# A change to a kernel

A Trainium2 kernel in Tile. Each change is traced through the code before it is run; then its result is given, and at the end why.

## The inputs

From the reference program:

~~~python
kernel_name = 'mk_gnn_preln_d2_gnn_r8_d3d61d'
~~~

The reference program's inputs, by name, type and shape:

~~~text
x: float32 [1250, 1024]
src: int32 [20000]
dst: int32 [20000]
edge_weight: float32 [20000]
L0_gnn_wenc: float32 [500, 1024]
L0_gnn_benc: float32 [500]
L0_gnn_wdec: float32 [1024, 500]
L0_gnn_bdec: float32 [1024]
L0_gnn_conv_weight: float32 [500, 500]
L0_gnn_lin_weight: float32 [500, 500]
L1_gnn_W: float32 [1024, 1024]
L1_gnn_b: float32 [1024]
~~~

## The kernel

This version passes the check below. Parts that the changes do not touch are left out, as marked.

~~~python
from contextlib import ExitStack
import concourse.bass as bass
import concourse.tile as tile
from concourse import mybir
from concourse.masks import make_identity
from concourse._compat import with_exitstack
F32 = mybir.dt.float32
FR = mybir.dt.float32r
F16 = mybir.dt.float16
BF16 = mybir.dt.bfloat16
I32 = mybir.dt.int32
AF = mybir.ActivationFunctionType
OP = mybir.AluOpType
AX = mybir.AxisListType
P = 128
EPS = 1e-5
MAGIC = 1.5 * 2.0**23
# ... lines 18 to 23 stand in the diff
    tc: tile.TileContext,
    x: bass.AP,
    src: bass.AP,
    dst: bass.AP,
    edge_weight: bass.AP,
    wencT: bass.AP,
    benc: bass.AP,
    wdecT: bass.AP,
    bdec: bass.AP,
    conv: bass.AP,
    linT: bass.AP,
# ... lines 35 to 37 left out
):
    nc = tc.nc
    N, D = x.shape
    E = src.shape[0]
    EMB = conv.shape[0]
    T = 125
    NT = N // T
    KD = D // P
    EC = EMB // T
    CH = 2 * T
    NCH = N // CH
    HALF = D // 2
    GS = 5
    NG = N // GS
    NB = NG // T
    GRAN = 8
    WIN = P
    NW = (E - WIN) // GRAN + 1
# ... lines 56 to 62 stand in the diff
    dram = ctx.enter_context(tc.tile_pool(name="dram", bufs=1, space=bass.MemoryType.DRAM))
    ps_acc = ctx.enter_context(tc.tile_pool(name="ps_acc", bufs=4, space=bass.MemoryType.PSUM))
    ps_t = ctx.enter_context(tc.tile_pool(name="ps_t", bufs=2, space=bass.MemoryType.PSUM))
    ps_oh = ctx.enter_context(tc.tile_pool(name="ps_oh", bufs=2, space=bass.MemoryType.PSUM))
    class Slots:
        def __init__(self, tag, n):
            self.tag = tag
            self.free = list(range(n))
            self.of = {}
        def tile(self, shape, dtype, name):
            i = self.free.pop(0)
            t = mem.tile(shape, dtype, tag=f"{self.tag}{i}", name=name)
            self.of[name] = i
            return t
        def give(self, *names):
            for name in names:
                self.free.append(self.of.pop(name))
    big = Slots("big", N_BIG)
    mid = Slots("mid", N_MID)
    win = dram.tile([NW, 3, WIN], F32, name="win")
    x1_d = dram.tile([NT, P, D], F32, name="x1_d")
    c_d = dram.tile([NT, P, N], BF16, name="c_d")
# ... lines 85 to 89 left out
        if m < n:
            nc.sync.dma_start(dst_[m:], src_[m:])
    wenc = []
    wenc_v = wencT.rearrange("(k p) e -> p k e", p=P)
    xs = {}
    def rows(a, t):
        return a[: min(P, N - t * T)]
# ... lines 97 to 102 stand in the diff
    for j, f in enumerate(wencf):
        nc.sync.dma_start(f, wenc_v[:, 2 * j : 2 * j + 2, :])
# ... lines 105 to 118 stand in the diff
    nc.scalar.activation(table, half_neg[:, 0:1], AF.Sigmoid)
    idle = const.tile([P, 512], BF16, name="idle")
    nc.vector.memset(idle, 0.0)
    warm = ps_oh.tile([P, 512], F32, tag="poh", name="warm")
    for _ in range(WARM):
        nc.tensor.matmul(warm, idle[:, :P], idle, start=True, stop=True)
    ident = const.tile([P, P], F32, name="ident")
    make_identity(nc, ident)
    ident_b = const.tile([P, P], BF16, name="ident_b")
    nc.vector.tensor_copy(ident_b, ident)
    ones_b = const.tile([P, 1], BF16, name="ones_b")
    nc.vector.memset(ones_b, 1.0)
    ones_f = const.tile([P, 1], F32, name="ones_f")
    nc.vector.memset(ones_f, 1.0)
    ints = mid.tile([P, 512], I32, "ints")
    nc.gpsimd.iota(ints[:, :NG], pattern=[[GS, NG]], base=0, channel_multiplier=0)
    thr = const.tile([P, NG], F16, name="thr")
    nc.vector.tensor_copy(thr, ints[:, :NG])
    nc.gpsimd.iota(ints[:, NG : NG + P], pattern=[[1, P]], base=0, channel_multiplier=0)
    cols = const.tile([P, P], BF16, name="cols")
    nc.vector.tensor_copy(cols, ints[:, NG : NG + P])
    nc.gpsimd.iota(
        ints[:T, NG + P : NG + P + NB], pattern=[[GS * T, NB]], base=0, channel_multiplier=GS
    )
    base_f = const.tile([T, NB], F32, name="base_f")
    nc.vector.tensor_copy(base_f, ints[:T, NG + P : NG + P + NB])
    mid.give("ints")
    def stats(xt, mv):
# ... lines 147 to 150 left out
    def root(mv, rs):
        ve = small.tile([T, 1], F32, name="ve")
        nc.vector.tensor_scalar_add(ve, mv[:, 1:2], EPS)
        nc.gpsimd.tensor_tensor(rs[:, 0:1], ve, half_neg[:T, 0:1], op=OP.pow)
    def shift(mv, rs):
        nc.vector.scalar_tensor_tensor(
            rs[:, 1:2], mv[:, 0:1], -1.0, rs[:, 0:1], op0=OP.mult, op1=OP.mult
        )
    def relu(to, xt, rs):
        nc.scalar.activation(to, xt, AF.Relu, bias=rs[:, 1:2], scale=rs[:, 0:1])
    def half_transposed(t, q, pool=ps_t, tag="pt"):
        hi, lo = hn[t // 2]
        at = slice(t % 2 * T, (t % 2 + 1) * T)
        p = pool.tile([P, 512], F32, tag=tag, name="pt")[:, : 4 * T].rearrange("p (k n) -> p k n", k=4)
        for k in range(4):
            kk = 4 * q + k
            nc.tensor.transpose(p[:, k, :], xs[t][:T, kk * P : (kk + 1) * P], ident[:T, :T])
        ks = slice(4 * q, 4 * q + 4)
        nc.scalar.copy(hi[:, ks, at], p)
        nc.vector.tensor_sub(lo[:, ks, at], p, hi[:, ks, at])
    hn = {}
    def begin_chunk(c):
        hn[c] = tuple(big.tile([P, KD, CH], FR, f"hn{s}{c}") for s in "hl")
    norms = {}
    def row_stats(t):
        norms[t] = tuple(small.tile([T, 2], F32, name=n) for n in ("mv", "rs"))
        stats(xs[t], norms[t][0])
        root(*norms[t])
    def normed(t):
        shift(*norms[t])
        relu(xs[t][:T], xs[t][:T], norms[t][1])
# ... lines 182 to 223 stand in the diff
                smp[:, h * nj : (h + 1) * nj].unsqueeze(2).to_broadcast([T, nj, NG // 2, 2]),
# ... lines 225 to 234 stand in the diff
        ps = ps_t.tile([P, 512], F32, tag="pt", name="pstart")
        for b in range(NB):
            for j in range(half):
                nc.tensor.matmul(
                    ps[:T, b : b + 1], c[:, j, b * T : (b + 1) * T], ones_b[:T],
                    start=(j == 0), stop=(j == half - 1),
                )
        big.give("cmp0", "cmp1")
        sf = const.tile([T, NB], F32, name="sf")
        row = const.tile([T, NB], I32, name="row")
        nc.vector.tensor_scalar(sf, ps[:T, :NB], -1.0, 0.0, op0=OP.add, op1=OP.max)
        nc.vector.tensor_scalar(row, sf, float(NW - 1), None, op0=OP.min)
        edges["row"] = row
    def edge_gather():
        row = edges["row"]
        ed = big.tile([T, NB, 3, WIN], F32, "ed")
        for b in range(NB):
            nc.gpsimd.indirect_dma_start(
                out=ed[:, b].rearrange("p f e -> p (f e)"), out_offset=None,
                in_=win.rearrange("r f e -> r (f e)"),
                in_offset=bass.IndirectOffsetOnAxis(ap=row[:, b : b + 1], axis=0),
            )
# ... lines 257 to 289 stand in the diff
        eb = const.tile([P, NG, 2], BF16, name="eb")
        ed4 = mid.tile([P, NG * 8], BF16, "ed4")
        ek = ed4[:, : NG * 2].rearrange("p (g z) -> p g z", z=2)
        ew = ed4[:, NG * 2 :].rearrange("p (g q z) -> p g q z", q=3, z=2)
        for b in range(NB):
            p = ps_t.tile([P, 5, T + 1], BF16, tag="pt", name=f"pe{b}")
            for f in range(5):
                nc.tensor.transpose(p[:, f, :T], f5[:, b, f, :], ident_b[:T, :T])
            gs = slice(b * T, (b + 1) * T)
            nc.vector.tensor_copy(eb[:, gs], p[:, 0, :T].unsqueeze(2).to_broadcast([P, T, 2]))
            nc.vector.tensor_copy(ek[:, gs], p[:, 1, :T].unsqueeze(2).to_broadcast([P, T, 2]))
            for q in range(3):
                nc.vector.tensor_copy(
                    ew[:, gs, q], p[:, 2 + q, :T].unsqueeze(2).to_broadcast([P, T, 2])
                )
        edges.update(eb=eb, ek=ek, ew=ew)
        mid.give("f5")
    def edge_count():
        hp = ps_t.tile([P, 4, T], F32, tag="pt", name="hp")
        nc.tensor.matmul(hp[:1, 0, 0:1], edges["hits"], ones_f[:T], start=True, stop=True)
        hit_i = const.tile([1, 1], I32, name="hit_i")
        nc.vector.tensor_copy(hit_i, hp[:1, 0, 0:1])
        edges["hit"] = hit_i
    A = {}
    C = {}
    degp = const.tile([T, NT, NT], F32, name="degp")
    M = GS * NT
    STEPS = CH // (PB * GS)
    built = []
    def one_hots(n):
        gs = slice(n * PB, (n + 1) * PB)
        eb, ek, ew = edges["eb"], edges["ek"], edges["ew"]
        t = mid.tile([P, PB * (P + 4 * M)], BF16, f"oh{n}")
        bo = t[:, : PB * P].rearrange("p (g b) -> p g b", g=PB)
        mv = t[:, PB * P :].rearrange("p (g q m) -> p g q m", g=PB, q=4)
        nc.vector.tensor_tensor(
            pairs(bo), pairs(cols).unsqueeze(1).to_broadcast([P, PB, P // 2, 2]),
            eb[:, gs].unsqueeze(2).to_broadcast([P, PB, P // 2, 2]), op=OP.is_equal,
        )
        nc.vector.tensor_tensor(
            pairs(mv[:, :, 0, :]), pairs(cols[:, :M]).unsqueeze(1).to_broadcast([P, PB, M // 2, 2]),
            ek[:, gs].unsqueeze(2).to_broadcast([P, PB, M // 2, 2]), op=OP.is_equal,
        )
        nc.vector.tensor_tensor(
            pairs(mv[:, :, 1:4, :]),
            pairs(mv[:, :, 0, :]).unsqueeze(2).to_broadcast([P, PB, 3, M // 2, 2]),
            ew[:, gs].unsqueeze(3).to_broadcast([P, PB, 3, M // 2, 2]), op=OP.mult,
        )
        built.append((n, bo, mv))
    def adjacency():
        n, bo, mv = built.pop(0)
        c, i = divmod(n, STEPS)
        if i == 0:
            A[c] = [big.tile([T, 2, m, CH], FR, f"A{c}_{q}") for q, (_, m) in enumerate(APARTS)]
        p = ps_oh.tile([P, 512], F32, tag="poh", name="poh")[:, : PB * 2 * M].rearrange(
            "p (g m) -> p g m", g=PB
        )
        for g in range(PB):
            left = bo[:, g, :]
            nc.tensor.matmul(
                p[:, g, :], left, mv[:, g, 0:2, :].rearrange("p q m -> p (q m)"),
                start=True, stop=False,
            )
            nc.tensor.matmul(p[:, g, M:], left, mv[:, g, 2, :], start=False, stop=False)
            nc.tensor.matmul(p[:, g, M:], left, mv[:, g, 3, :], start=False, stop=True)
        mid.give(f"oh{n}")
        v = p.rearrange("p g (w a d) -> p w a g d", w=2, d=GS)
        at = slice(i * PB * GS, (i + 1) * PB * GS)
        parts = [
            [v[:T, 1, a0 : a0 + m]]
            + [t[:, s, :, at].rearrange("p a (g d) -> p a g d", d=GS) for s in range(2)]
            for (a0, m), t in zip(APARTS, A[c])
        ]
        for whole, hi, lo in parts:
            nc.scalar.copy(hi, whole)
        per = T // (PB * GS)
        j, k = divmod(n, per)
        if k == 0:
            C[j] = mid.tile([P, NT, T], BF16, f"cnt{j}")
        nc.scalar.copy(
# ... lines 370 to 372 left out
        for whole, hi, lo in parts:
            nc.vector.tensor_sub(lo, whole, hi)
        if k == per - 1:
            nc.vector.tensor_add(C[j][:T, j, :], C[j][:T, j, :], ident_b[:T, :T])
            nc.vector.tensor_reduce(degp[:, :, j], C[j][:T], AX.X, OP.add)
            move(c_d[:, :, j * T : (j + 1) * T].rearrange("a p d -> p a d"), C[j])
            mid.give(f"cnt{j}")
    todo = list(range(NG // PB))
    owed = [0.0]
    def edge_work(n):
        owed[0] += n
        while owed[0] >= 1 - 1e-6 and (todo or built):
# ... lines 385 to 391 stand in the diff
        hf = mid.tile([T, CH], F32, f"hf{c}_{ec}")
        nc.scalar.activation(
            hf, p[:T, :CH], AF.Sigmoid, bias=benc_sb[:, ec : ec + 1], scale=1.0
        )
        nc.scalar.copy(hT[c][:, 0, ec, :], hf)
        nc.vector.tensor_sub(hT[c][:, 1, ec, :], hf, hT[c][:, 0, ec, :])
        mid.give(f"hf{c}_{ec}")
    def encode(c, between):
        hi, lo = hn[c]
        hT[c] = big.tile([T, 2, EC, CH], FR, f"hT{c}")
        def left(k, ec, s):
# ... lines 403 to 427 stand in the diff
        f = mid.tile([P, 1024], F32, f"{name}f")
        size = 1
        for w in view.shape[1:]:
            size *= w
        fv = f[:n, :size]
        if len(view.shape) == 3:
            fv = fv.rearrange("p (a b) -> p a b", a=view.shape[1])
        move(fv, view)
        if extra is not None:
            nc.sync.dma_start(f[n : n + 1, :size], extra.rearrange("(a b) -> a b", a=1))
            n += 1
        staged[name] = (f[:n, :size], n, size)
    def split(name, low):
        f, n, size = staged.pop(name)
        w = big.tile([n, 2, size], FR, name)
        nc.scalar.copy(w[:, 0], f)
        low.tensor_sub(w[:, 1], f, w[:, 0])
        mid.give(f"{name}f")
        return w
    def load_square(ap, name):
        v = ap.rearrange("(k p) e -> p k e", p=T)
        for j in range(2):
            load(T, v[:, 2 * j : 2 * j + 2, :], f"{name}{j}")
    def split_square(name):
        ws = [split(f"{name}{j}", nc.gpsimd) for j in range(2)]
        return lambda k, s: ws[k // 2][:, s, (k % 2) * EMB : (k % 2 + 1) * EMB]
    hl = {}
    h2 = {}
    def linear(c, lin, between):
        hl[c] = mid.tile([T, EC, CH], F32, f"hl{c}")
        for ec in range(EC):
            es = slice(ec * T, (ec + 1) * T)
            p = ps_acc.tile([P, 512], F32, tag="acc", name="plin")
            product(
                p[:T, :CH],
                [
                    ([lin(k, s)[:, es] for s in range(2)], [hT[c][:, s, k, :] for s in range(2)])
                    for k in range(EC)
                ],
            )
            nc.scalar.copy(hl[c][:, ec, :], p[:T, :CH])
            between()
    def convolve(c, cv, between):
        h2[c] = big.tile([T, 2, 2, EMB], FR, f"h2_{c}")
        for i in range(2):
            p = ps_acc.tile([P, 512], F32, tag="acc", name="pconv")
            ns = slice(i * T, (i + 1) * T)
            product(
                p[:T, :EMB],
                [
                    ([hT[c][:, s, k, ns] for s in range(2)], [cv(k, s) for s in range(2)])
# ... lines 479 to 481 left out
            nc.scalar.copy(h2[c][:, 0, i, :], p[:T, :EMB])
            nc.vector.tensor_sub(h2[c][:, 1, i, :], p[:T, :EMB], h2[c][:, 0, i, :])
            between()
        big.give(f"hT{c}")
    aggT = {}
    def aggregate(c, between):
        agg = aggT[c] = big.tile([T + 1, 2, EC, CH], FR, f"agg{c}")
        nc.gpsimd.memset(agg[96:, 0, 0, :].bitcast(F32), 1.0)
        nc.gpsimd.memset(agg[96:, 1, 0, :].bitcast(F32), 0.0)
        for ec in range(EC):
            es = slice(ec * T, (ec + 1) * T)
            p = ps_acc.tile([P, 512], F32, tag="acc", name="pagg")
            terms = []
            for (a0, n), t in zip(APARTS, A[c]):
                for a in range(n):
                    s_ = a0 + a
                    terms.append(
                        (
                            [h2[s_ // 2][:, s, s_ % 2, es] for s in range(2)],
# ... lines 501 to 507 stand in the diff
            nc.vector.tensor_sub(agg[:T, 1, ec], h, agg[:T, 0, ec])
# ... lines 509 to 588 stand in the diff
    for c in range(NCH):
        convolve(c, cv, lambda: edge_work(1))
    big.give("conv0", "conv1")
# ... lines 592 to 598 stand in the diff
        elif c == 2:
            load(T, wdec_v[:, 2, :], "wdec2")
            load(T, wdec_v[:, 3, :], "wdec3")
            load_x(0)
        elif c == 3:
            wdec.extend(split(f"wdec{k}", nc.gpsimd) for k in range(EC))
            load_x(1)
    big.give(*(f"h2_{c}" for c in range(NCH)))
    mid.give("ed4")
    dinv = const.tile([T, NT], F32, name="dinv")
    deg = const.tile([T, NT], F32, name="deg")
    nc.vector.tensor_reduce(deg, degp, AX.X, OP.add)
    nc.gpsimd.tensor_tensor(dinv, deg, half_neg[:T], op=OP.pow)
    nc.sync.dma_start(dinv_d.rearrange("(t p) -> p t", p=T), dinv)
    CPARTS = ((0, 4), (4, 4), (8, 2))
    ct, cr = {}, {}
    sc = const.tile([T, NT], F32, name="sc")
    def load_counts(c):
        for t in (2 * c, 2 * c + 1):
            cr[t] = mid.tile([P, N], BF16, f"cr{t}")
            move(cr[t], c_d[t])
    def begin_counts(c):
        ct[c] = [mid.tile([T, m, CH], FR, f"ct{c}_{q}") for q, (_, m) in enumerate(CPARTS)]
    def counts(c, n):
        i, q = divmod(n, 3)
        t = 2 * c + i
        k0, m = CPARTS[q]
        p = ps_t.tile([P, 4, 2 * T], BF16, tag="pt", name="pct")
        for k in range(m):
            nc.tensor.transpose(
                p[:T, k, :T], cr[t][:T, (k0 + k) * T : (k0 + k + 1) * T], ident_b[:T, :T]
            )
        nc.scalar.copy(ct[c][q][:, :, i * T : (i + 1) * T], p[:T, :m, :T])
    def bias_factor(t):
        sp = small.tile([T, 2], F32, name="sp")
        for q in range(2):
            junk = mid.tile([T, N // 2], F32, f"junk{t}_{q}")
            nc.vector.scalar_tensor_tensor(
                junk, cr[t][:T, q * (N // 2) : (q + 1) * (N // 2)], 1.0, dinv_b[q],
                op0=OP.mult, op1=OP.mult, accum_out=sp[:, q : q + 1],
            )
            mid.give(f"junk{t}_{q}")
        mid.give(f"cr{t}")
        nc.vector.tensor_add(sc[:, t : t + 1], sp[:, 0:1], sp[:, 1:2])
        nc.vector.tensor_scalar(
            sc[:, t : t + 1], sc[:, t : t + 1], dinv[:, t : t + 1], None, op0=OP.mult
        )
    rs2 = const.tile([T, NT, 2], F32, name="rs2")
    y, yf, w1 = {}, {}, []
    w1_v = w1T.rearrange("(k p) e -> p k e", p=P)
    b1_sb = mid.tile([T, D], F32, "b1")
    dinv_b = [mid.tile([T, N // 2], F32, f"dinv_b{q}") for q in range(2)]
    def low_of_y(t):
        nc.vector.tensor_sub(y[t][:, 1], yf[t], y[t][:, 0])
        mid.give(f"yf{t}")
    for t in range(NT):
# ... lines 655 to 657 left out
        for half in range(2):
            cs = slice(half * HALF, (half + 1) * HALF)
            p = ps_acc.tile([P, 512], F32, tag="acc", name="pdec")
            terms = []
            for k in range(EC):
                r = T + (k == 0)
                terms.append(
                    (
                        [aggT[c][:r, s, k, ns] for s in range(2)],
                        [wdec[k][:r, s, cs] for s in range(2)],
                    )
# ... lines 669 to 674 stand in the diff
        rs = rs2[:, t, :]
# ... lines 676 to 685 stand in the diff
        nc.scalar.copy(y[t][:, 0], yf[t])
        mid.give(f"x{t}")
        if i == 1:
            big.give(f"agg{c}")
        if t == 2:
            nc.sync.dma_start(b1_sb, b1.partition_broadcast(T))
            for q in range(2):
                nc.sync.dma_start(
                    dinv_b[q],
                    dinv_d[q * (N // 2) : (q + 1) * (N // 2)].partition_broadcast(T),
                )
# ... lines 697 to 737 stand in the diff
        for t in (2 * c, 2 * c + 1):
            r = mid.tile([P, D], F32, f"res{t}")
            move(rows(r, t), rows(x1_d[t], t))
            x1[t] = r[:T]
            nc.vector.scalar_tensor_tensor(
                x1[t], b1_sb, sc[:, t : t + 1], x1[t], op0=OP.mult, op1=OP.add
            )
        units = [(2 * c + i, half) for i in range(2) for half in range(2)]
        ps = {u: ps_acc.tile([P, 512], F32, tag="acc", name="pout") for u in units}
        def multiply(u, m):
            t, half = u
            for n, (i, j) in enumerate(PARTS):
                nc.tensor.matmul(
                    ps[u][:T, :], z[c][m // 2][:, i, m % 2, (t % 2) * T : (t % 2 + 1) * T],
                    w1[m][:, j, half * HALF : (half + 1) * HALF],
                    start=(m == 0 and n == 0), stop=(m == KD - 1 and n == 2),
                )
        more = c + 1 < NCH
        if more:
            begin_counts(c + 1)
        for m in range(KD // 2):
            for u in units:
                multiply(u, m)
            if more:
                counts(c + 1, m)
        for n, u in enumerate(units):
            t, half = u
            for m in range(KD // 2, KD):
                multiply(u, m)
            if more and n < 2:
                counts(c + 1, 4 + n)
            cs = slice(half * HALF, (half + 1) * HALF)
            nc.vector.scalar_tensor_tensor(
                x1[t][:, cs], ps[u][:T, :], dinv[:, t : t + 1], x1[t][:, cs],
                op0=OP.mult, op1=OP.add,
            )
            move(out[t * T : (t + 1) * T, cs], x1[t][:, cs])
        mid.give(*(f"res{2 * c + i}" for i in range(2)), *(f"z{c}_{q}" for q in range(KD // 2)))
    for c in range(NCH):
# ... lines 777 to 782 stand in the diff
            bias_factor(2 * c + 3)
    return nc.values_load(edges["hit"], min_val=0, max_val=E)
TABLES = 2
BLK = 8
EARLIER = 1024.0
@with_exitstack
def tile_any_edges(
    ctx: ExitStack,
# ... lines 791 to 793 left out
    dst: bass.AP,
# ... lines 795 to 799 left out
    conv: bass.AP,
    linT: bass.AP,
# ... lines 802 to 804 left out
):
    nc = tc.nc
    N, D = x.shape
    E = src.shape[0]
    EMB = conv.shape[0]
    NN = N * N
    NT = -(-N // P)
    KD = D // P
    EC = 4
# ... lines 814 to 816 left out
    node_tiles = [(t * P, min(P, N - t * P)) for t in range(NT)]
    node_chunks = [(t, node_tiles[t : t + 4]) for t in range(0, NT, 4)]
    const = ctx.enter_context(tc.tile_pool(name="const", bufs=1))
    small = ctx.enter_context(tc.tile_pool(name="small", bufs=3))
    dram = ctx.enter_context(tc.tile_pool(name="dram", bufs=1, space=bass.MemoryType.DRAM))
    ps_acc = ctx.enter_context(tc.tile_pool(name="ps_acc", bufs=4, space=bass.MemoryType.PSUM))
    ps_t = ctx.enter_context(tc.tile_pool(name="ps_t", bufs=2, space=bass.MemoryType.PSUM))
    ps_mm = ctx.enter_context(tc.tile_pool(name="ps_mm", bufs=2, space=bass.MemoryType.PSUM))
    tables = [dram.tile([NN + P, 2], F32, name=f"table{r}") for r in range(TABLES)]
    key_d = dram.tile([NC, P], F32, name="key_d")
    ident = const.tile([P, P], F32, name="ident")
    make_identity(nc, ident)
    eps = const.tile([P, 1], F32, name="eps")
    nc.vector.memset(eps, EPS)
    x1 = [const.tile([P, D], F32, name=f"x1_{t}") for t in range(NT)]
    hh = const.tile([P, EC * N + NT * EMB], F32, tag="hh", name="hh")
    hlT = hh[:EP, : EC * N].rearrange("p (c n) -> p c n", c=EC)
    h2 = hh[:, EC * N :].rearrange("p (t e) -> p t e", t=NT)
    wts = const.tile([P, KD * EMB + 2 * EC * EMB], F32, tag="wts", name="wts")
    wenc_sb = wts[:, : KD * EMB].rearrange("p (k e) -> p k e", k=KD)
    conv_sb = wts[:EP, KD * EMB : KD * EMB + EC * EMB].rearrange("p (k e) -> p k e", k=EC)
    lin_sb = wts[:EP, KD * EMB + EC * EMB :].rearrange("p (k e) -> p k e", k=EC)
    wdec_sb = const.tile([EP, EC, D], F32, name="wdec_sb")
    benc_sb = const.tile([EP, EC], F32, name="benc_sb")
    bias_d = const.tile([P, D], F32, tag="bias", name="bias_d")
    def layernorm_stats(t, pt, mv):
        st = small.tile([P, 2, 6], F32, name="st")
        for i in range(2):
            nc.vector.bn_stats(st[:pt, i, :], x1[t][:pt, i * HALF : (i + 1) * HALF])
        nc.vector.bn_aggr(mv, st[:pt])
    def layernorm_scale(n, m, mv, rs):
        nc.scalar.activation(rs[:n, :m, 0], mv[:n, :m, 1], AF.Sqrt, bias=eps[:n], scale=1.0)
        nc.vector.reciprocal(rs[:n, :m, 0], rs[:n, :m, 0])
        nc.vector.scalar_tensor_tensor(
            rs[:n, :m, 1], mv[:n, :m, 0], -1.0, rs[:n, :m, 0], op0=OP.mult, op1=OP.mult
        )
    with tc.tile_pool(name="first", bufs=2) as work, tc.tile_pool(name="edges", bufs=1) as ep:
        zeros = ep.tile([P, N], F32, name="zeros")
        nc.gpsimd.memset(zeros, 0.0)
        ndiff = ep.tile([P, P], I32, name="ndiff")
        nc.gpsimd.iota(ndiff, pattern=[[1, P]], base=0, channel_multiplier=-1)
        spare_i = ep.tile([P, 1], I32, name="spare_i")
        nc.gpsimd.iota(spare_i, pattern=[[0, 1]], base=NN, channel_multiplier=1)
        for r in range(TABLES):
            rows = tables[r][:NN, :].rearrange("(s d) c -> s (d c)", s=N)
            for t, (n0, pt) in enumerate(node_tiles):
                for i in range(2):
                    nc.scalar.dma_start(rows[n0 : n0 + pt, i * N : (i + 1) * N], zeros[:pt, :])
# ... lines 865 to 867 left out
        for c0 in range(0, NC, P):
# ... lines 869 to 871 left out
            for what, arr in (("s", src), ("d", dst)):
                e = work.tile([P, P], I32, tag=f"edge_{what}", name=f"edge_{what}{c0}")
# ... lines 874 to 881 left out
                ids.append(e)
            key = work.tile([P, P], F32, name=f"key{c0}", tag="key")
            nc.vector.scalar_tensor_tensor(
                key[:n], ids[0][:n], float(N), ids[1][:n], op0=OP.mult, op1=OP.add
            )
            nc.sync.dma_start(key_d[c0 : c0 + n, :], key[:n])
            pk = ps_t.tile([P, 4, P], F32, tag="pt", name=f"pk{c0}")
# ... lines 889 to 942 left out
        for t, (n0, pt) in enumerate(node_tiles):
# ... lines 944 to 951 left out
        def edges(n):
# ... lines 953 to 961 left out
        for t, (n0, pt) in enumerate(node_tiles):
# ... lines 963 to 967 left out
        for c0, tiles in [(t, node_tiles[t : t + 2]) for t in range(0, NT, 2)]:
# ... lines 969 to 971 left out
            for i, (n0, pt) in enumerate(tiles):
                t = c0 + i
                hn = work.tile([P, D], F32, tag="hn", name=f"hn{t}")
# ... lines 975 to 979 left out
                    p = ps_t.tile([P, 4, P], F32, tag="pt", name=f"pt{t}_{g}")
# ... lines 981 to 989 left out
                p = ps_acc.tile([P, 512], F32, tag="acc", name=f"ph{c0}_{ec}")
# ... lines 991 to 1008 left out
                p = ps_acc.tile([P, 512], F32, tag="acc", name=f"pl{c0}_{ec}")
# ... lines 1010 to 1021 left out
    second = ctx.enter_context(tc.tile_pool(name="second", bufs=1))
# ... lines 1023 to 1028 left out
    for n, (t0, tiles) in enumerate(node_chunks):
        m0 = tiles[0][0]
        nodes = sum(pt for _, pt in tiles)
        acc = [ps_acc.tile([P, 512], F32, tag="acc", name=f"pa{n}_{ec}") for ec in range(EC)]
        for s, (s0, sp) in enumerate(node_tiles):
            parts = []
# ... lines 1035 to 1048 left out
            p = ps_t.tile([P, 4, P], F32, tag="pt", name=f"pc{n}_{s}")
# ... lines 1050 to 1059 left out
        for ec in range(EC):
# ... lines 1061 to 1063 left out
        for i, (n0, pt) in enumerate(tiles):
# ... lines 1065 to 1082 left out
    for t, (n0, pt) in enumerate(node_tiles):
        nc.vector.tensor_add(cT[:pt, t, n0 : n0 + pt], cT[:pt, t, n0 : n0 + pt], ident[:pt, :pt])
    g = const.tile([P, NT, D], F32, tag="hh", name="g")
    for t, (n0, pt) in enumerate(node_tiles):
        hn = second.tile([P, D], F32, tag="raw", bufs=4, name=f"hn2_{t}")
# ... lines 1088 to 1092 left out
            p = ps_t.tile([P, 4, P], F32, tag="pt", name=f"pt2_{t}_{q}")
# ... lines 1094 to 1099 left out
        for half in range(2):
# ... lines 1101 to 1109 left out
    for t, (n0, pt) in enumerate(node_tiles):
        o = second.tile([P, D], F32, tag="raw", bufs=4, name=f"o{t}")
        for half in range(2):
            cols = slice(half * HALF, (half + 1) * HALF)
            p = ps_acc.tile([P, 512], F32, tag="acc", name=f"po{t}_{half}")
# ... lines 1115 to 1124 left out
def kernel(x, src, dst, edge_weight, L0_gnn_wenc, L0_gnn_benc, L0_gnn_wdec, L0_gnn_bdec,
# ... lines 1126 to 1137 left out
    arrays, args = {}, []
    for name, a in ins.items():
        a = _np.ascontiguousarray(a)
        arrays[f"in_{name}_dram"] = a
        args.append(nc.dram_tensor(f"in_{name}_dram", a.shape, mybir.dt.from_np(a.dtype), kind="ExternalInput").ap())
    args.append(nc.dram_tensor("out_0_dram", tuple(x.shape), F32, kind="ExternalOutput").ap())
# ... lines 1144 to 1149 left out
~~~

## The check

Each version is built for the chip and then run in the instruction-level simulator with its race detector on. The run must end, and the outputs must be finite and agree with the reference within bounds. A version can fail by a data race, a semaphore race, a deadlock, NaN or inf, wrong values, a read of memory that it has not written, or a refusal by the build. The simulator fills memory that was never written with NaN and refuses most reads of bytes that still belong to an earlier tile. Tile gives a tile its slot at its first write; tiles of one tag take their slots in the order in which the code first writes them, while other ready work may be reordered; a deadlock over slots is found when the kernel is built.

## Change 1, to the kernel above

~~~diff
--- before.py
+++ after.py
@@ -18,6 +18,39 @@
 N_BIG = 18
 N_MID = 14
 WARM = 22
+ORDER = {
+    (0, -1): "stats 0, norm 0, stats 1, high 0, norm 1, low 0, half 0 0, half 0 1, half 1 0, half 1 1, high 1, low 1, high 2, lowp 2, stats 2, high 3, low 3",
+    (0, 0): "norm 2, stats 3",
+    (0, 2): "norm 3, stats 4",
+    (0, 4): "half 2 0, half 2 1, norm 4, stats 5",
+    (0, 5): "half 3 0",
+    (0, 6): "half 3 1, norm 5",
+    (1, 0): "stats 6, half 4 0",
+    (1, 1): "half 4 1",
+    (1, 2): "norm 6, stats 7",
+    (1, 3): "half 5 0",
+    (1, 4): "norm 7, starts 0",
+    (1, 5): "half 5 1, load 8, load 9",
+    (1, 6): "starts 1",
+    (2, 0): "stats 8, half 6 0",
+    (2, 1): "half 6 1",
+    (2, 2): "norm 8, stats 9",
+    (2, 3): "half 7 0",
+    (2, 4): "norm 9, starts 2",
+    (2, 5): "half 7 1",
+    (2, 6): "rows, gather",
+    (3, 0): "half 8 0",
+    (3, 1): "half 8 1, lin",
+    (3, 2): "fields",
+    (3, 3): "half 9 0",
+    (3, 5): "half 9 1",
+    (3, 6): "keys",
+    (4, 0): "columns",
+    (4, 1): "count, conv",
+    (4, 3): "splitlin, work",
+    (4, 5): "work",
+    (4, 7): "work",
+}
 @with_exitstack
 def kernel_body(
     ctx: ExitStack,
@@ -56,7 +89,6 @@
     NS = E // GRAN
     PB = 5
     APARTS = ((0, 4), (4, 4), (8, 2))
-    ctx.enter_context(tc.manual_schedule())
     const = ctx.enter_context(tc.tile_pool(name="const", bufs=1))
     mem = ctx.enter_context(tc.tile_pool(name="mem", bufs=1))
     small = ctx.enter_context(tc.tile_pool(name="small", bufs=4))
@@ -97,6 +129,8 @@
     def load_x(t):
         xs[t] = mid.tile([P, D], F32, f"x{t}")
         move(rows(xs[t], t), rows(x[t * T :, :], t))
+    in_order = ExitStack()
+    in_order.enter_context(tc.manual_schedule())
     load_x(0)
     load_x(1)
     wencf = [mid.tile([P, 2, EMB], F32, f"wencf{j}") for j in range(KD // 2)]
@@ -105,14 +139,14 @@
     benc_sb = const.tile([T, EC], F32, name="benc_sb")
     nc.sync.dma_start(benc_sb, benc)
     dsb = const.tile([T, NS // T, GRAN], I32, name="dsb")
-    nc.sync.dma_start(dsb, dst.rearrange("(p j g) -> p j g", p=T, g=GRAN))
-    for t in range(2, 6):
+    for t in range(2, 8):
         load_x(t)
     for i, a in enumerate((src, dst, edge_weight)):
         v = bass.AP(a.tensor, a.offset, [[GRAN, NW], [1, WIN]])
         if a.dtype != F32:
             v = v.bitcast(F32)
         move(win[:, i, :], v)
+    nc.sync.dma_start(dsb, dst.rearrange("(p j g) -> p j g", p=T, g=GRAN))
     half_neg = const.tile([P, NT], F32, name="half_neg")
     nc.vector.memset(half_neg, -0.5)
     table = const.tile([P, 1], F32, name="table")
@@ -182,42 +216,31 @@
     wenc.extend(big.tile([P, 2, 2, EMB], FR, f"wenc{j}") for j in range(KD // 2))
     def high_wenc(j):
         nc.scalar.copy(wenc[j][:, 0], wencf[j])
-    def low_wenc(j):
-        nc.vector.tensor_sub(wenc[j][:, 1], wencf[j], wenc[j][:, 0])
+    def low_wenc(j, low=nc.vector):
+        low.tensor_sub(wenc[j][:, 1], wencf[j], wenc[j][:, 0])
         mid.give(f"wencf{j}")
-    begin_chunk(0)
-    row_stats(0)
-    normed(0)
-    row_stats(1)
-    high_wenc(0)
-    normed(1)
-    low_wenc(0)
-    half_transposed(0, 0)
-    half_transposed(0, 1)
-    half_transposed(1, 0, ps_oh, "poh")
-    half_transposed(1, 1, ps_oh, "poh")
-    mid.give("x0", "x1")
-    for j in range(1, KD // 2):
-        high_wenc(j)
-        low_wenc(j)
     def pairs(ap):
         names = "abcdef"[: len(ap.shape) - 1]
         return ap.rearrange(f"{' '.join(names)} (y z) -> {' '.join(names)} y z", z=2)
     PARTS = ((0, 0), (0, 1), (1, 0))
-    def product(p, terms):
+    def product(p, terms, between=None):
         for part, (i, j) in enumerate(PARTS):
             for n, (left, right) in enumerate(terms):
                 nc.tensor.matmul(
                     p, left[i], right[j],
                     start=(part == 0 and n == 0), stop=(part == 2 and n == len(terms) - 1),
                 )
+            if part == 1 and between:
+                between()
     edges = {}
-    def edge_starts():
-        smp = const.tile([T, NS // T, 2], F16, name="smp")
-        nc.vector.tensor_copy(smp, dsb[:, :, 0:1].to_broadcast([T, NS // T, 2]))
+    def edge_starts(h):
         nj = NS // T // 2
-        both = []
-        for h in range(2):
+        both = edges.setdefault("both", [])
+        if h == 0:
+            edges["smp"] = const.tile([T, NS // T, 2], F16, name="smp")
+            nc.vector.tensor_copy(edges["smp"], dsb[:, :, 0:1].to_broadcast([T, NS // T, 2]))
+        smp = edges["smp"]
+        if h < 2:
             c = big.tile([T, nj, NG], BF16, f"cmp{h}")
             nc.vector.tensor_tensor(
                 pairs(c), pairs(thr[:T]).unsqueeze(1).to_broadcast([T, nj, NG // 2, 2]),
@@ -225,10 +248,11 @@
                 op=OP.is_gt,
             )
             both.append(c)
-        c, half = both[0], nj // 2
-        nc.vector.tensor_add(c, c, both[1])
-        nc.vector.tensor_add(c[:, :half], c[:, :half], c[:, half:])
-        edges["below"] = c
+        else:
+            c, half = both[0], nj // 2
+            nc.vector.tensor_add(c, c, both[1])
+            nc.vector.tensor_add(c[:, :half], c[:, :half], c[:, half:])
+            edges["below"] = c
     def edge_rows():
         c = edges["below"]
         half = c.shape[1] // 2
@@ -257,33 +281,36 @@
         edges["ed"] = ed
     def edge_fields():
         ed = edges["ed"]
-        wk = big.tile([T, 7, NB, WIN], F32, "wk")
+        wk = edges["wk"] = big.tile([T, 7, NB, WIN], F32, "wk")
         sf, df, dd, m, a, key, r = (wk[:, i] for i in range(7))
-        f5 = mid.tile([T, NB, 5, WIN], BF16, "f5")
-        nc.vector.tensor_copy(sf, ed[:, :, 0, :].bitcast(I32))
-        nc.vector.tensor_copy(df, ed[:, :, 1, :].bitcast(I32))
-        nc.vector.tensor_tensor(
+        f5 = edges["f5"] = mid.tile([T, NB, 5, WIN], BF16, "f5")
+        hit = edges["hits"] = const.tile([T, 1], F32, name="hit")
+        w = ed[:, :, 2, :]
+        pool, vec = nc.gpsimd, nc.vector
+        pool.tensor_copy(sf, ed[:, :, 0, :].bitcast(I32))
+        pool.tensor_scalar(a, sf, 1.0 / T, -0.496, op0=OP.mult, op1=OP.add)
+        pool.tensor_scalar(a, a, MAGIC, None, op0=OP.add)
+        pool.tensor_scalar(a, a, -MAGIC, None, op0=OP.add)
+        vec.tensor_copy(df, ed[:, :, 1, :].bitcast(I32))
+        vec.tensor_tensor(
             dd, df, base_f.unsqueeze(2).to_broadcast([T, NB, WIN]), op=OP.subtract
         )
-        nc.vector.tensor_scalar(m, dd, 0.0, None, op0=OP.is_ge)
-        hit = edges["hits"] = const.tile([T, 1], F32, name="hit")
-        nc.vector.scalar_tensor_tensor(
+        vec.tensor_scalar(m, dd, 0.0, None, op0=OP.is_ge)
+        vec.scalar_tensor_tensor(
             m.rearrange("p b e -> p (b e)"), dd.rearrange("p b e -> p (b e)"), float(GS),
             m.rearrange("p b e -> p (b e)"), op0=OP.is_lt, op1=OP.mult, accum_out=hit,
         )
-        nc.vector.tensor_scalar(a, sf, 1.0 / T, -0.496, op0=OP.mult, op1=OP.add)
-        nc.vector.tensor_scalar(a, a, MAGIC, None, op0=OP.add)
-        nc.vector.tensor_scalar(a, a, -MAGIC, None, op0=OP.add)
+        vec.tensor_copy(f5[:, :, 2, :], w)
+        pool.tensor_sub(r, w, f5[:, :, 2, :])
+        pool.tensor_copy(f5[:, :, 3, :], r)
+        pool.tensor_sub(f5[:, :, 4, :], r, f5[:, :, 3, :])
+    def edge_keys():
+        wk, f5 = edges["wk"], edges["f5"]
+        sf, df, dd, m, a, key, r = (wk[:, i] for i in range(7))
         nc.vector.scalar_tensor_tensor(f5[:, :, 0, :], a, -float(T), sf, op0=OP.mult, op1=OP.add)
         nc.vector.scalar_tensor_tensor(key, a, float(GS), dd, op0=OP.mult, op1=OP.add)
         nc.vector.scalar_tensor_tensor(key, key, 1.0, m, op0=OP.add, op1=OP.mult)
         nc.vector.tensor_scalar(f5[:, :, 1, :], key, -1.0, None, op0=OP.add)
-        w = ed[:, :, 2, :]
-        nc.vector.tensor_copy(f5[:, :, 2, :], w)
-        nc.vector.tensor_sub(r, w, f5[:, :, 2, :])
-        nc.vector.tensor_copy(f5[:, :, 3, :], r)
-        nc.vector.tensor_sub(f5[:, :, 4, :], r, f5[:, :, 3, :])
-        edges["f5"] = f5
         big.give("ed", "wk")
     def edge_columns():
         f5 = edges["f5"]
@@ -385,7 +412,7 @@
             owed[0] -= 1
             if todo:
                 one_hots(todo.pop(0))
-            while len(built) > (2 if todo else 0):
+            if len(built) > 2 or not todo:
                 adjacency()
     hT = {}
     def encoded(c, ec, p):
@@ -403,25 +430,31 @@
             return wenc[k // 2][:, s, k % 2, ec * T : (ec + 1) * T]
         if c == 0:
             ps = [ps_acc.tile([P, 512], F32, tag="acc", name="penc") for _ in range(EC)]
-            for k in range(KD):
+            def multiply(ec, k):
+                for n, (i, j) in enumerate(PARTS):
+                    nc.tensor.matmul(
+                        ps[ec][:T, :CH], left(k, ec, i), hn[c][j][:, k, :],
+                        start=(k == 0 and n == 0), stop=(k == KD - 1 and n == 2),
+                    )
+            for k in range(KD // 2):
                 for ec in range(EC):
-                    for n, (i, j) in enumerate(PARTS):
-                        nc.tensor.matmul(
-                            ps[ec][:T, :CH], left(k, ec, i), (hi, lo)[j][:, k, :],
-                            start=(k == 0 and n == 0), stop=(k == KD - 1 and n == 2),
-                        )
+                    multiply(ec, k)
                 between(k)
             for ec in range(EC):
+                for k in range(KD // 2, KD):
+                    multiply(ec, k)
                 encoded(c, ec, ps[ec])
+                between(KD // 2 + ec)
         else:
             for ec in range(EC):
                 p = ps_acc.tile([P, 512], F32, tag="acc", name="penc")
                 product(
                     p[:T, :CH],
                     [([left(k, ec, s) for s in range(2)], (hi[:, k, :], lo[:, k, :])) for k in range(KD)],
+                    lambda: between(2 * ec),
                 )
                 encoded(c, ec, p)
-                between(ec)
+                between(2 * ec + 1)
         big.give(f"hnh{c}", f"hnl{c}")
     staged = {}
     def load(n, view, name, extra=None):
@@ -501,7 +534,7 @@
                             [t[:, s, a, :] for s in range(2)],
                         )
                     )
-            product(p[:T, :CH], terms)
+            product(p[:T, :CH], terms, between)
             h = hl[c][:, ec, :]
             nc.vector.tensor_add(h, h, p[:T, :CH])
             nc.scalar.copy(agg[:T, 0, ec], h)
@@ -509,80 +542,40 @@
             between()
         big.give(*(f"A{c}_{i}" for i in range(len(APARTS))))
         mid.give(f"hl{c}")
-    begin_chunk(1)
-    cv = lin = None
+    parts = {}
+    halves = []
+    def half(t, q):
+        half_transposed(t, q, *((ps_oh, "poh") if t == 1 else (ps_t, "pt")))
+        halves.append(t)
+        if halves.count(t) == 2:
+            mid.give(f"x{t}")
+    def split_lin():
+        parts["lin"] = split_square("lin")
+    what = {
+        "stats": row_stats, "norm": normed, "half": half, "load": load_x,
+        "high": high_wenc, "low": low_wenc, "lowp": lambda j: low_wenc(j, nc.gpsimd),
+        "starts": edge_starts, "rows": edge_rows, "gather": edge_gather, "fields": edge_fields,
+        "keys": edge_keys, "columns": edge_columns, "count": edge_count,
+        "lin": lambda: load_square(linT, "lin"), "conv": lambda: load_square(conv, "conv"),
+        "splitlin": split_lin, "work": lambda: edge_work(1),
+    }
+    def between(slot):
+        for step in ORDER.get(slot, "").split(", "):
+            if step:
+                name, *args = step.split()
+                what[name](*map(int, args))
+    begin_chunk(0)
+    between((0, -1))
     for c in range(NCH):
-        def between_first(k):
-            if k == 0:
-                row_stats(2)
-            elif k == 2:
-                normed(2)
-                row_stats(3)
-            elif k == 3:
-                half_transposed(2, 0)
-            elif k == 4:
-                half_transposed(2, 1)
-                normed(3)
-            elif k == 5:
-                half_transposed(3, 0)
-            elif k == 6:
-                half_transposed(3, 1)
-                mid.give("x2", "x3")
-                row_stats(4)
-            elif k == 7:
-                normed(4)
-                row_stats(5)
-        def between(ec):
-            t = 2 * c + 2
-            if t < NT:
-                if ec == 0:
-                    begin_chunk(c + 1)
-                    half_transposed(t, 0)
-                    half_transposed(t, 1)
-                    normed(t + 1)
-                elif ec == 1:
-                    half_transposed(t + 1, 0)
-                elif ec == 2:
-                    half_transposed(t + 1, 1)
-                    mid.give(f"x{t}", f"x{t + 1}")
-                    if t + 2 < NT:
-                        row_stats(t + 2)
-                elif t + 2 < NT:
-                    normed(t + 2)
-                    row_stats(t + 3)
-            if c == 1:
-                if ec == 0:
-                    load_x(6)
-                    load_x(7)
-                elif ec == 1:
-                    edge_starts()
-                    load_x(8)
-                    load_x(9)
-                elif ec == 2:
-                    edge_rows()
-                    edge_gather()
-            elif c == 2:
-                if ec == 1:
-                    edge_fields()
-                elif ec == 3:
-                    edge_columns()
-                    load_square(linT, "lin")
-            elif c > 2:
-                if (c, ec) == (4, 0):
-                    edge_count()
-                    load_square(conv, "conv")
-                if (c, ec) == (4, 1):
-                    parts["lin"] = split_square("lin")
-                edge_work(10 / 8)
-        parts = {}
-        if c == 0:
-            encode(c, between_first)
-        else:
-            encode(c, between)
+        if c + 1 < NCH:
+            begin_chunk(c + 1)
+        encode(c, lambda n: between((c, n)))
+    in_order.close()
+    cv = None
     lin = parts["lin"]
     big.give(*(f"wenc{j}" for j in range(KD // 2)))
     for c in range(NCH):
-        linear(c, lin, lambda: edge_work(0.5))
+        linear(c, lin, lambda: edge_work(0.65))
         if c == 1:
             cv = split_square("conv")
     big.give("lin0", "lin1")
@@ -592,7 +585,7 @@
     wdec_v = wdecT.rearrange("(k p) e -> p k e", p=T)
     wdec = []
     for c in range(NCH):
-        aggregate(c, lambda: edge_work(20 / 16))
+        aggregate(c, lambda: edge_work(0.75))
         if c == 1:
             load(T, wdec_v[:, 0, :], "wdec0", bdec)
             load(T, wdec_v[:, 1, :], "wdec1")
@@ -669,6 +662,8 @@
                 )
             product(p[:T, :], terms)
             nc.vector.tensor_add(xt[:, cs], xt[:, cs], p[:T, :])
+            if 5 <= t < 8:
+                counts(0, 2 * (t - 5) + half)
         if t + 2 < NT:
             load_x(t + 2)
         mv = small.tile([T, 2], F32, name="mv")
@@ -676,10 +671,12 @@
         stats(xt, mv)
         root(mv, rs)
         move(rows(x1_d[t], t), rows(xs[t], t))
-        if t > 0:
+        if 0 < t < NT - 1:
             low_of_y(t - 1)
         shift(mv, rs)
         nc.vector.tensor_scalar(rs, rs, dinv[:, t : t + 1], None, op0=OP.mult)
+        if t == NT - 1:
+            low_of_y(t - 1)
         yf[t] = mid.tile([T, D], F32, f"yf{t}")
         y[t] = big.tile([T, 2, D], FR, f"y{t}")
         relu(yf[t], xt, rs)
@@ -697,41 +694,48 @@
         elif t == 3:
             load_counts(0)
             begin_counts(0)
-        elif 5 <= t < 8:
-            counts(0, 2 * (t - 5))
-            counts(0, 2 * (t - 5) + 1)
-        if t == 7:
-            bias_factor(0)
-        elif t == 8:
-            bias_factor(1)
+        if 4 <= t < 7:
+            load(P, w1_v[:, t - 4, :], f"w1_{t - 4}")
+        if 6 <= t < 9:
+            w1.append(split(f"w1_{t - 6}", nc.gpsimd))
     low_of_y(NT - 1)
     big.give(*(f"wdec{k}" for k in range(EC)))
-    for k in range(KD):
+    for k in range(len(w1), KD):
         load(P, w1_v[:, k, :], f"w1_{k}")
-        w1.append(split(f"w1_{k}", nc.gpsimd))
+        w1.append(split(f"w1_{k}", nc.vector if k < 5 else nc.gpsimd))
     z = {}
     def gathered(c):
         z[c] = [mid.tile([P, 2, 2, CH], FR, f"z{c}_{q}") for q in range(KD // 2)]
-        groups = [list(range(6)), [6], [7]] if c == 0 else [[m] for m in range(KD)]
-        for ms in groups:
-            ps = [
-                (ps_acc if i < 4 else ps_oh).tile(
-                    [P, 512], F32, tag="acc" if i < 4 else "poh", name="pz"
-                )
-                for i in range(len(ms))
-            ]
-            for k in range(NT):
-                for m, p in zip(ms, ps):
+        ps = {}
+        def multiply(ms, ks):
+            for k in ks:
+                for m in ms:
                     for s in range(2):
                         nc.tensor.matmul(
-                            p[:, :CH], y[k][:, s, m * P : (m + 1) * P], ct[c][k // 4][:, k % 4, :],
+                            ps[m][:, :CH], y[k][:, s, m * P : (m + 1) * P],
+                            ct[c][k // 4][:, k % 4, :],
                             start=(k == 0 and s == 0), stop=(k == NT - 1 and s == 1),
                         )
-            for m, p in zip(ms, ps):
-                nc.scalar.copy(z[c][m // 2][:, 0, m % 2, :], p[:, :CH])
-                nc.vector.tensor_sub(
-                    z[c][m // 2][:, 1, m % 2, :], p[:, :CH], z[c][m // 2][:, 0, m % 2, :]
-                )
+        def begin(m, pool=ps_acc, tag="acc"):
+            ps[m] = pool.tile([P, 512], F32, tag=tag, name="pz")
+        def end(m):
+            p, zt = ps.pop(m), z[c][m // 2]
+            nc.scalar.copy(zt[:, 0, m % 2, :], p[:, :CH])
+            nc.vector.tensor_sub(zt[:, 1, m % 2, :], p[:, :CH], zt[:, 0, m % 2, :])
+        first = 6 if c == 0 else 0
+        if first:
+            for m in range(first):
+                begin(m, *((ps_oh, "poh") if m < 2 else (ps_acc, "acc")))
+            multiply(range(4), range(4))
+            multiply(range(4, first), range(4))
+            multiply(range(first), range(4, NT - 2))
+            for m in range(first):
+                multiply([m], range(NT - 2, NT))
+                end(m)
+        for m in range(first, KD):
+            begin(m)
+            multiply([m], range(NT))
+            end(m)
         mid.give(*(f"ct{c}_{q}" for q in range(len(CPARTS))))
     def finish(c):
         x1 = {}
@@ -777,6 +781,9 @@
         if c + 1 < NCH:
             load_counts(c + 1)
         gathered(c)
+        if c == 0:
+            bias_factor(0)
+            bias_factor(1)
         finish(c)
         if c + 1 < NCH:
             bias_factor(2 * c + 2)
~~~

### Trace

1. Hunks in order.
- `ORDER`: step names per (chunk, slot).
- `tc.manual_schedule()` moves into `in_order`, closed after the encode loop.
- `dsb` load moves after the `win` moves; `load_x` covers 2..7.
- `low_wenc` takes an engine; the prologue becomes `ORDER[(0,-1)]`; `product` gains a hook after part 1; `edge_starts` splits into h = 0, 1, 2.
- `edge_fields` moves part of its work to GpSimd; `edge_keys` is split off.
- `edge_work`: `while` becomes `if`.
- `encode`, `aggregate`: new hook points on "acc" tiles; new `edge_work` rates.
- Decoder: `counts(0, ·)` per half, `low_of_y` moved, early `w1` loads and splits.
- `gathered` reordered over "acc" and "poh"; `bias_factor(0/1)` moved after `gathered(0)`.

2. Sizes. `APARTS` covers 10 tiles, so NT = 10, N = 1250, NCH = 5, NG = 250, NB = 2, KD = 8, EC = 4. `todo` has 50 entries, STEPS = 10, `per` = 5.

3. Mid slots at the start (N_MID = 14): x0, x1, wencf0..3, x2..x7 make 12; `ints` makes 13 and is given back. Slot (0,-1) gives x0, x1 and wencf0..3, leaving 6. Loads 8 and 9 at (1,5) come after x2..x5 are given. No pop from an empty list.

4. Are stats, norm and half in order for every t? t=2: (0,-1), (0,0), (0,4). t=3: (0,0), (0,2), (0,5)/(0,6). t=4: (0,2), (0,4), (1,0)/(1,1). t=5: (0,4), (0,6), (1,3)/(1,5). t=6: (1,0), (1,2), (2,0). t=7: (1,2), (1,4), (2,3). t=8, 9: loaded (1,5), stats (2,0), (2,2), halves in chunk 3. `hn[t//2]` is made by `begin_chunk(c + 1)` before `encode(c)`, and is complete before `encode(t//2)`. The `small` tags hold at most two live `rs`, under `bufs=4`. Slots 0..7 are all called: c=0 gives k=0..3 and 4+ec, other chunks give 2ec and 2ec+1.

5. `encode(0)` PSUM: four "acc" tiles, `start` at k=0,n=0, `stop` at k=7,n=2. The hooks use "pt" only, so each group keeps its own bank and bits. All four `wenc` tiles are written in (0,-1).

6. Big slots (18) while encoding. Chunk 2: wenc 4, hT0..2, hn2, hn3 4, cmp 2 give 13; "rows" frees cmp, "gather" takes `ed`. Chunk 3: 4 + 4 + hn3/hn4 4 + ed + wk = 14, freed at (3,6). Chunk 4: 4 + 5 + 2 + lin 2 = 13; three `work` calls build one-hots 0..2, and the third runs adjacency 0: A0 adds 3, 16. Inside the limit.

7. Is A[c] complete before `aggregate(c)`? After call n, n−2 adjacencies are done while `todo` lasts. Encode 3 calls; linear 20 × 0.65 = 13, total 16; convolve 10, total 26, so 24 done (A0, A1 complete). `aggregate` now calls its hook twice per ec, 8 × 0.75 = 6 per chunk. After agg0: 32 calls, 30 done, A2 complete. After agg1: 38/36; agg2 needs 30. After agg2: 44/42; agg3 needs 40. After agg3: 50 calls. Call 50 pops the last `todo`, has `built` of 3, and runs one adjacency: 48 done, `built` holds n=48 and 49.

8. `aggregate(4)` reads `A[4]`, which needs all 50. `terms` is built for ec=0 and `product` traces parts 0 and 1 before its hook. The first hook gives `owed` 0.75, no work. Part 2 is traced; the hook after ec=0 gives 1.5 and runs adjacency 48. In ec=1 the mid-product hook gives 0.5 + 0.75 = 1.25 and runs adjacency 49. The count is rechecked: linear has NCH × EC = 20 hooks if its printed `between()` is once per ec, which it is; convolve has 5 × 2 = 10. `owed` is 0 entering the aggregates (13.0 within the 1e-6 slack), and 6.0 per chunk leaves 0. ORDER holds "work" at (4,3), (4,5), (4,7): three. The total before agg4 is 3 + 13 + 10 + 24 = 50.

9. The old `while len(built) > (2 if todo else 0)` drained `built` on the call that emptied `todo`. Old total before agg4: 10 + 10 + 10 + 4 × 5 = 50, so the drain was what completed A4. The new `if len(built) > 2 or not todo: adjacency()` pops only one per call. The outer `while owed[0] >= 1 - 1e-6` needs `owed` ≥ 1, and it is about 0 after call 50. So 52 calls are needed and only 50 precede `aggregate(4)`.

10. Which bytes are missing? n=48, 49 have c=4, i=8, 9, so `at` = 200:225 and 225:250 of `A4_q[:, s, :, at]`. The ec=0 matmuls read `t[:, s, a, :]`, all 250 columns, in program order before those writes. Tile tracks them as read then write, so the later writes wait on the reads and nothing races. The slots "big{i}" were used by earlier tiles, so columns 200:250 still belong to an earlier tile: the simulator refuses that read. Lines 501 to 507 appear in the diff and add no drain; lines 592 to 598 likewise hold only the loads.

11. Is anything met earlier? Big slots through linear: wenc given, hn4 given: hT 5, lin 2, conv 2, A0, A1 6 = 15. Convolve: hT swaps for h2 (one extra transient), conv 2, A0..A2 9: 17. Aggregate: h2 5, A0..A2 9, agg0 15; A3 begins at adjacency 30, the 33rd call, in agg1, after A0 is given. wdec 4 after c=3: h2 5, agg0..3 4, A4 3, wdec 4 = 16, agg4 17. No overflow.

12. GpSimd in `edge_fields`: all operands are SBUF, copies, scalar add/mult and `tensor_sub`; the I32 to F32 copy and the BF16 outputs are engine-side casts. The Trainium skill does not say whether the build accepts each form; the GpSimd `tensor_sub` into FR already runs in `split_square`. `edge_keys` reads a, sf, dd, m after their writes; `ed`, `wk` are given afterwards.

13. Decoder: `counts(0, 0..5)` at t=5..7 follow `load_counts(0)` at t=3. `w1_0..2` load at t=4..6 and split at t=6..8. cr0, cr1 stay until after `gathered(0)`. Mid at t=6: b1, dinv_b 2, cr 2, ct 3, x6..x8, yf 2, w1f up to 3 approaches 14 to 16. With x6, x7, x8, yf5, w1_0f, w1_1f the count is 14; yf5 is given before yf6 is taken, x6 before w1_2f. It fits at 14. At t=9: 8 + x9 + yf8, then yf9. `gathered(0)`: 8 + cr2, cr3 + z 4 = 14, then ct is given before the junk tiles. In `finish(0)`: b1, dinv 2, cr 2, z 4, res 2, ct1 3 = 14. It fits.

14. `gathered(0)`: m=0,1 on "poh", m=2..5 on "acc", each with `start` at k=0 and `stop` at k=9; m=6 waits for a freed "acc" slot after `end(2)`. No cycle.

15. Weighing: the slot counts reach 14 but hold, so the build is expected to succeed. The certain fault is step 10: `aggregate(4)`, ec=0, reads columns 200:250 of A4 before adjacencies 48 and 49 write them, in reused slots. The forecast is a refused read of unwritten or foreign bytes, ahead of any NaN.

Verdict before the run: it reads memory that it has not written, or goes out of bounds (chance of passing: 5 in 100).

### Result

The version read memory that it had not written, or went out of bounds.

~~~text
RuntimeError: Attempt to read data for sbuf tensor A4_0_3117 (id: 211) accessed memory that's potentially conflicting with
  - A0_2_1137 (line 106, id: 136)
~~~

## Trying a fix

Steps 9 and 10 found it: `A4_0_3117` is the reader's tile, read before adjacencies 48 and 49 fill it, and `A0_2_1137` is the earlier tile still owning bytes there. Call 50 must drain `built`; restoring the inner loop does this without moving any earlier call.

~~~diff
--- before.py
+++ after.py
@@ -413,5 +413,5 @@
             if todo:
                 one_hots(todo.pop(0))
-            if len(built) > 2 or not todo:
+            while len(built) > (2 if todo else 0):
                 adjacency()
     hT = {}
~~~

Call 50, at the last hook of `aggregate(3)`, now runs adjacencies 47, 48 and 49, so A4 is full before `aggregate(4)` reads it. Earlier calls still run one adjacency each, and no slot peak moves. The total is exactly 50. The remaining risk is a hidden decoder fault: big reaches 18 at t=9 and mid reaches 14, both inside the limits. Chance of passing: 86 in 100.

The patched version passed the check.

The pass confirms that the drain puts adjacencies 48 and 49 before `aggregate(4)`, and that the hidden decoder fault did not appear; the patched version was not run on a chip. It cures the fault and gives up spreading the last three adjacencies. "Call 50 must drain `built`" is too strong: a drain before `aggregate(4)` would also do. "Earlier calls still run one adjacency each" is false: calls 1 and 2 run none.

## Why change 1 failed

The rule comes from the message and the check: most reads of bytes still belonging to an earlier tile are refused. Tile orders accesses as the code writes them, so a producer written after its reader cannot help. Before the change, the inner `while` ran the owed adjacencies on the call that emptied `todo`.

By the code, a chip would be harmed too: in `agg4`, `ec=0` would be computed from stale bytes for the last 50 nodes, and the first two parts of `ec=1` for the last 25 (not run).

The trace in hindsight. The fault was found by counting 50 calls against the 52 needed: the deciding counts of steps 7 to 10 hold. Step 10's remark that lines 592 to 598 hold only the loads is false: the diff shows the `aggregate` call and its `edge_work` hook there. Step 7 had counted that hook, so the forecast stands.

The build succeeded, which settles the slot counts and the GpSimd forms of step 12 for the builder. The patched version passed with the same hook rates, so 50 calls are enough once the last one drains `built`.

To carry over. When deferred producer work is paced by fractional hooks and the drain rule or rates change, count the trips up to each consumer, including the pipeline lag left after the queue empties, and check the last chunk first.
